# A change to a kernel

A Trainium2 kernel in raw Bass. Each change is traced through the code before it is run; then its result is given, and at the end why.

## The inputs

From the reference program:

~~~python
kernel_name = 'mk_flamingo_gated_d2_seqx_r4_66d0e7'
~~~

The reference program's inputs, by name, type and shape:

~~~text
x: float32 [16, 128, 1024]
ctx_4096: float32 [16, 128, 1024]
mask_1x1xSxS2_bk0: bool [1, 1, 128, 128]
g_xattn: float32 [2]
g_ffn: float32 [2]
L0_xattn_Wq: float32 [512, 128]
L0_xattn_Wk: float32 [512, 128]
L0_xattn_Wv: float32 [512, 128]
L0_xattn_Wo: float32 [128, 512]
L0_xattn_bo: float32 [128]
L0_xattn_g: float32 [1, 128, 1]
L0_ffn_Wb: float32 [1024, 1024]
L0_ffn_bias: float32 [1024]
L0_ffn_Wr: float32 [8, 1024]
L0_ffn_A: float32 [8, 16, 1024]
L0_ffn_Bm: float32 [8, 1024, 16]
L1_xattn_Wq: float32 [1024, 4096]
L1_xattn_Wk: float32 [1024, 1024]
L1_xattn_Wv: float32 [1024, 1024]
L1_xattn_Wo: float32 [4096, 1024]
L1_ffn_weight: float32 [1024, 1024]
L1_ffn_bias: float32 [1024]
L1_ffn_gate_w: float32 [8, 1024]
L1_ffn_in_channel_scale: float32 [8, 1024]
L1_ffn_out_channel_scale: float32 [8, 1024]
~~~

## The kernel

This version passes the check below. Parts that the changes do not touch are left out, as marked.

~~~python
from contextlib import ExitStack
import math
import numpy as np
import concourse.bass as bass
from concourse import mybir
F32 = mybir.dt.float32
F32R = mybir.dt.float32r
U8 = mybir.dt.uint8
U32 = mybir.dt.uint32
ALU = mybir.AluOpType
ACT = mybir.ActivationFunctionType
AX = mybir.AxisListType
P = 128
BANK = 512
FIRST = 1
BATCH, SEQ, DM = 16, 128, 1024
KT = DM // P
EPS = 1e-5
SPLIT = (("hi", "hi"), ("hi", "lo"), ("lo", "hi"))
def linear_attention_moe_stage(nc, x_in, c_in, WqT, WkT, Wv, WoT, bo, g_norm, gate_x, gate_f, WbT, bias, AT, WrT,
# ... lines 21 to 26 left out
    with ExitStack() as ctx:
# ... lines 28 to 40 left out
        ident, ones = sb("ident", [P, P]), sb("ones", [P, P])
# ... lines 42 to 44 left out
        bo_sb, sc, tgf = sb("bo", [P, 1]), sb("sc", [P, 1]), sb("tgf", [P, 1])
        tgx, gn = sb("tgx", [P, 1]), sb("gn", [P, 1])
        tgb = sb("tgb", [P, DM])
        x_sb = [sb(f"xin{i}", [P, DM]) for i in range(2)]
# ... lines 49 to 60 left out
        o_sb = sb("o_sb", [P, DM])
        ss, rn = sb("ss", [P, KT]), sb("rn", [P, KT])
        t_sb = sb("t_sb", [P, DM])
        x1, x1b = sb("x1", [P, DM]), sb("x1b", [P, DM])
        sq = x1
# ... lines 66 to 75 left out
        raw = [t_sb, x1, x1b, x2]
        p_k = ps("k", DM)
# ... lines 78 to 80 left out
        p_g = ps("g", BANK)
# ... lines 82 to 86 left out
        S = {n: sem(n) for n in names.split()}
# ... lines 88 to 90 left out
        LN = {n: {k: sem(f"ln_{n}_{k}") for k in ("moments", "rstd", "done")} for n in ("x", "1", "2")}
# ... lines 92 to 128 left out
        def _(sp):
            for name in ("ctxT_free", "xnT_free", "x2_free"):
                sp.sem_inc(S[name], 1)
            small = ((bo_sb, bo), (gn, g_norm), (tgx, gate_x), (tgf, gate_f), (tgb, bias), (prio_sb, prio),
# ... lines 133 to 138 left out
            for i in range(W_CHUNKS):
# ... lines 140 to 142 left out
                sp.dma_start(raw[i % 4][:, 0:src.shape[1]], src).then_inc(w_land[i % 4], 16)
                if i < 2:
                    sp.dma_start(c_sb[i][:, :], c_in[i]).then_inc(c_land[i], 16)
                    sp.dma_start(x_sb[i][:, :], x_in[i]).then_inc(x_land[i], 16)
            def body(z):
                if z.att:
                    sp.wait_ge(S["tr_out"], FIRST + z.unit(("ctx", 1)) + 1)
                    sp.dma_start(tview(ctxT_out, z.s), cT[:, :, :]).then_inc(S["ctxT_st"], 16)
                if z.ffn and z.c != BATCH - 1 and z.c != BATCH:
                    sp.wait_ge(S["x1_done"], FIRST + z.s)
                    sp.dma_start(x_sb[1 - z.par][:, :], batch(x_in, z.s + 1)).then_inc(x_land[1 - z.par], 16)
                    sp.dma_start(c_sb[1 - z.par][:, :], batch(c_in, z.s + 1)).then_inc(c_land[1 - z.par], 16)
                if z.ffn:
                    sp.wait_ge(S["x2_done"], FIRST + z.s)
                    sp.dma_start(batch(x_out, z.s - 1), x2[:, :]).then_inc(S["x2_st"], 16)
                if z.att:
                    sp.wait_ge(S["ctxT_st"], z.s * 16 + 16)
                    sp.sem_inc(S["ctxT_free"], 1)
                if z.ffn:
                    sp.wait_ge(S["tr_out"], FIRST + z.unit(("n", 1)) + 1)
# ... lines 163 to 165 left out
                    sp.wait_ge(S["xnT_st"], z.s * 16)
                    sp.sem_inc(S["xnT_free"], 1)
            steps(sp, body)
            for n in ("ctxT_st", "x2_st", "xnT_st"):
                sp.wait_ge(S[n], 16 * BATCH)
# ... lines 171 to 177 stand in the diff
            def lo(part, src, view=lambda t: t):
                return nc.gpsimd.tensor_tensor(view(part["lo"][:, :]), src, view(part["hi"][:, :]).bitcast(F32),
                                               ALU.subtract)
            nc.gpsimd.memset(eps[:, :], EPS).then_inc(S["const_pool"], 1)
            nc.gpsimd.memset(half_neg[:, :], -0.5).then_inc(S["const_pool"], 1)
            nc.gpsimd.memset(ones[:, :], 1.0).then_inc(S["const_pool"], 1)
            nc.gpsimd.memset(ident[:, :], 0.0).then_inc(S["const_pool"], 1)
            pool.wait_ge(S["const_pool"], FIRST + 4)
            nc.gpsimd.affine_select(out=ident[:, :], in_=ident[:, :], compare_op=ALU.not_equal, fill=1.0,
                                    base=0, pattern=[[-1, P]], channel_multiplier=1).then_inc(S["const_pool"], 1)
            pool.wait_ge(S["const_in"], 16 * 11)
            pool.wait_ge(S["const_act"], FIRST + 2)
            nc.gpsimd.tensor_scalar(tgb[:, :], tgb[:, :], tgf[:, 0:1], None, ALU.mult).then_inc(S["const_pool"], 1)
            nc.gpsimd.tensor_scalar(sc[:, :], tgx[:, :], gn[:, 0:1], math.sqrt(SEQ), ALU.mult, ALU.mult)\
                .then_inc(S["const_pool"], 1)
            for i in range(W_CHUNKS):
                pool.wait_ge(S["w_hi"], FIRST + i + 1)
                if i < 2:
                    lo((wq, wk)[i], raw[i][:, 0:HID]).then_inc(S["w_lo"], 1)
                else:
                    nc.gpsimd.tensor_tensor(wb["lo"][:, i - 2, :], raw[i % 4][:, :],
                                            wb["hi"][:, i - 2, :].bitcast(F32), ALU.subtract).then_inc(S["w_lo"], 1)
            pool.wait_ge(S["const_pool"], FIRST + 7)
            def rstd(n, b):
                st, mv, rs = ln[n]
                sems = LN[n]
                pool.wait_ge(sems["moments"], FIRST + 4 * b + 4)
                pool.wait_ge(sems["done"], FIRST + b)
                nc.gpsimd.tensor_tensor(rs[:, :], mv[:, 1:2], eps[:, :], ALU.add).then_inc(sems["rstd"], 1)
                pool.wait_ge(sems["rstd"], FIRST + 2 * b + 1)
                nc.gpsimd.tensor_tensor(rs[:, :], rs[:, :], half_neg[:, 0:1], ALU.pow).then_inc(sems["rstd"], 1)
            def prepare(b, par):
                rstd("x", b)
                pool.wait_ge(S["in_hi"], FIRST + 2 * b + 1)
                lo(cc, c_sb[par][:, :]).then_inc(S["in_lo"], 1)
                pool.wait_ge(S["in_hi"], FIRST + 2 * b + 2)
                lo(xn, xn_f[:, :]).then_inc(S["in_lo"], 1)
            prepare(0, 0)
            def body(z):
                s = z.s
                def q_norm(r):
                    pool.wait_ge(S["qrec_done"], FIRST + z.at(KT, r + 1))
                    nc.gpsimd.tensor_tensor(heads(qs[r % 4][:, :]), heads(qs[r % 4][:, :]), spread(qrec[r % 2][:, :], DH),
                                            ALU.mult).then_inc(S["qnorm"], 1)
                if z.ffn:
                    pool.wait_ge(S["ss_out"], FIRST + s)
                    nc.gpsimd.tensor_tensor(rn[:, :], ss[:, :], half_neg[:, :], ALU.pow).then_inc(S["ss_pow"], 1)
                    pool.wait_ge(S["ss_pow"], FIRST + s)
                    pool.wait_ge(S["xnT_free"], FIRST + s - 1)
                    nc.gpsimd.tensor_tensor(diag[:, :, :], ident[:, :].rearrange("p (o n) -> p o n", o=1)
                                            .to_broadcast([P, KT, P]), spread(rn[:, :], P), ALU.mult)\
# ... lines 229 to 238 stand in the diff
                    rstd("1", s - 1)
                if z.att:
                    q_norm(2)
                if z.ffn:
                    pool.wait_ge(S["x1_done"], FIRST + s)
                    nc.gpsimd.tensor_tensor(x1b[:, :], x1[:, :], tgb[:, :], ALU.add).then_inc(S["x1b_done"], 1)
                if z.att:
                    q_norm(3)
                    q_norm(4)
                if z.ffn:
                    pool.wait_ge(S["xT_hi"], FIRST + s)
                    nc.gpsimd.tensor_tensor(xT["lo"][:, :, :], xT_f[:, :, :], xT["hi"][:, :, :].bitcast(F32),
                                            ALU.subtract).then_inc(S["xT_lo"], 1)
                if z.att:
                    for r in range(5, KT):
                        q_norm(r)
                if z.ffn:
# ... lines 256 to 269 stand in the diff
            act.wait_ge(S["const_in"], 16 * 11)
            A(tgx[:, :], tgx[:, :], ACT.Tanh).then_inc(S["const_act"], 1)
            A(tgf[:, :], tgf[:, :], ACT.Tanh).then_inc(S["const_act"], 1)
            act.wait_ge(S["avo_done"], FIRST + 1)
            A(avo[:, :, :], p_k[:, :].rearrange("p (h o) -> p h o", h=H), ACT.Copy).then_inc(S["const_act"], 1)
            for i in range(W_CHUNKS):
                act.wait_ge(w_land[i % 4], 16 * (i // 4) + 16)
                if i < 2:
                    A((wq, wk)[i]["hi"][:, :], raw[i][:, 0:HID], ACT.Copy).then_inc(S["w_hi"], 1)
                else:
                    A(wb["hi"][:, i - 2, :], raw[i % 4][:, :], ACT.Copy).then_inc(S["w_hi"], 1)
            act.wait_ge(S["const_pool"], FIRST + 7)
            def prepare(b, par, half):
                act.wait_ge(c_land[par], 16 * half + 16)
                act.wait_ge(S["k_proj"], FIRST + b * MT)
                A(cc["hi"][:, :], c_sb[par][:, :], ACT.Copy).then_inc(S["in_hi"], 1)
                act.wait_ge(LN["x"]["done"], FIRST + b + 1)
                act.wait_ge(S["q_proj"], FIRST + b * KT)
                A(xn["hi"][:, :], xn_f[:, :], ACT.Copy).then_inc(S["in_hi"], 1)
            prepare(0, 0, 0)
            def body(z):
                s = z.s
                def copy_out(name):
# ... lines 293 to 302 left out
                    A(dst, t3, ACT.Copy).then_inc(S["tr_out"], 1)
                def k_exp(m):
                    act.wait_ge(S["kmax_done"], FIRST + z.at(MT, m + 1))
                    A(ke[:, m, :], p_k[:, :], ACT.Exp, bias=kneg[:, m:m + 1], accum_out=ksum[:, m:m + 1])\
                        .then_inc(S["kexp"], 1)
                def q_exp(r):
                    act.wait_ge(S["qsub"], FIRST + z.at(KT, r + 1))
                    A(qs[r % 4][:, :], qs[r % 4][:, :], ACT.Exp).then_inc(S["qexp"], 1)
                if z.att:
# ... lines 312 to 315 left out
                    act.wait_ge(S["w2_out"], FIRST + s)
                for r in range(KT):
                    if z.att:
# ... lines 319 to 325 left out
                    if z.ffn and r == 4:
                        act.wait_ge(S["lora_done"], FIRST + s - 1)
                        act.wait_ge(S["xT_lo"], FIRST + s - 1)
                        act.wait_ge(S["in_lo"], FIRST + (z.at(2, 2) if z.att else 2 * s))
                        copy_out(("x", 0))
                        copy_out(("x", 1))
                        act.wait_ge(S["tr_out"], FIRST + z.unit(("x", 1)) + 1)
                        act.wait_ge(S["y_done"], FIRST + s - 1)
                        A(xT["hi"][:, :, :], xT_f[:, :, :], ACT.Copy).then_inc(S["xT_hi"], 1)
                    if z.ffn and r == 5:
                        act.wait_ge(S["route_max"], FIRST + s)
                        A(ex[:, :], p_g[:, ER:ER + NE], ACT.Exp, bias=sm[:, 0:1]).then_inc(S["route_exp"], 1)
                if z.att:
# ... lines 339 to 343 left out
                if z.ffn:
# ... lines 345 to 347 left out
                if z.att:
                    for r in range(6, KT):
                        act.wait_ge(S["k_used"], FIRST + z.at(KT, r - 1))
                        copy_out(("k", r))
                    if z.c != BATCH - 1:
                        prepare(s + 1, 1 - z.par, z.half + (1 if z.par else 0))
# ... lines 354 to 366 stand in the diff
                for k in ("moments", "done"):
                    dve.sem_inc(LN[n][k], 1)
            V = nc.vector
            def norm(n, src, dst, b, free):
                st, mv, rs = ln[n]
                sems = LN[n]
# ... lines 373 to 376 left out
                dve.wait_ge(sems["done"], FIRST + b)
                dve.sem_inc(sems["moments"], 1)
                V.bn_aggr(mv[:, :], st[:, :, :]).then_inc(sems["moments"], 1)
            def norm_apply(n, src, dst, b):
                st, mv, rs = ln[n]
                dve.wait_ge(LN[n]["rstd"], FIRST + 2 * b + 2)
                V.tensor_scalar(dst[:, :], src[:, :], mv[:, 0:1], rs[:, 0:1], ALU.subtract, ALU.mult)\
                    .then_inc(LN[n]["done"], 1)
            def prepare(b, par, half):
                dve.wait_ge(x_land[par], 16 * half + 16)
                norm("x", x_sb[par], xn_f, b, None)
            def prepare_apply(b, par, ffn=0):
                dve.wait_ge(S["in_lo"], FIRST + 2 * b)
                if not isinstance(ffn, int) or ffn > 0:
                    dve.wait_ge(S["xT_lo"], FIRST + ffn)
                    dve.wait_ge(S["lora_done"], FIRST + ffn)
                norm_apply("x", x_sb[par], xn_f, b)
            prepare(0, 0, 0)
            prepare_apply(0, 0)
            def body(z):
                s = z.s
                def k_max(m):
                    dve.wait_ge(S["k_proj"], FIRST + z.at(MT, m + 1))
                    dve.wait_ge(S["kexp"], FIRST + z.at(MT, m))
                    V.tensor_reduce(kneg[:, m:m + 1], p_k[:, :], AX.X, ALU.max, negate=True)\
                        .then_inc(S["kmax_done"], 1)
                def q_shift(r):
                    dve.wait_ge(S["q_proj"], FIRST + z.at(KT, r + 1))
                    dve.wait_ge(S["qsub"], FIRST + z.at(KT, r))
                    V.tensor_reduce(qmax[:, :], heads(p_q[:, :]), AX.X, ALU.max).then_inc(S["qmax_done"], 1)
                    dve.wait_ge(S["qmax_done"], FIRST + z.at(KT, r + 1))
                    if r >= 4:
                        dve.wait_ge(S["tr_done"], FIRST + z.unit(("q", r - 4)) + 1)
                    V.tensor_tensor(heads(qs[r % 4][:, :]), heads(p_q[:, :]), spread(qmax[:, :], DH), ALU.subtract)\
                        .then_inc(S["qsub"], 1)
                def q_total(r):
                    dve.wait_ge(S["qexp"], FIRST + z.at(KT, r + 1))
                    dve.wait_ge(S["qrec_done"], FIRST + z.at(KT, r))
                    V.tensor_reduce(qsum[:, :], heads(qs[r % 4][:, :]), AX.X, ALU.add).then_inc(S["qsum_done"], 1)
                    dve.wait_ge(S["qsum_done"], FIRST + z.at(KT, r + 1))
                    dve.wait_ge(S["qnorm"], FIRST + z.at(KT, max(r - 1, 0)))
# ... lines 418 to 443 stand in the diff
                        tiny(0)
                        V.tensor_reduce(sm[:, 0:1], p_g[:, ER:ER + NE], AX.X, ALU.max, negate=True)\
                            .then_inc(S["route_max"], 1)
                        dve.wait_ge(S["route_exp"], FIRST + s)
                        V.tensor_reduce(sm[:, 1:2], ex[:, :], AX.X, ALU.max).then_inc(S["route_step"], 1)
                        tiny(1)
                        V.scalar_tensor_tensor(out=tmp[:, :], in0=ex[:, :], scalar=sm[:, 1:2], in1=prio_sb[:, :],
                                               op0=ALU.is_equal, op1=ALU.mult).then_inc(S["route_step"], 1)
# ... lines 452 to 457 left out
                        V.scalar_tensor_tensor(out=rt[:, :], in0=sel[:, :], scalar=-4.0, in1=ex[:, :],
                                               op0=ALU.mult, op1=ALU.add).then_inc(S["route_step"], 1)
# ... lines 460 to 462 left out
                        V.scalar_tensor_tensor(out=tmp[:, :], in0=rt[:, :], scalar=sm[:, 3:4], in1=prio_sb[:, :],
                                               op0=ALU.is_equal, op1=ALU.mult).then_inc(S["route_step"], 1)
# ... lines 465 to 467 left out
                        V.scalar_tensor_tensor(out=sel[:, :], in0=prio_sb[:, :], scalar=sm[:, 4:5], in1=sel[:, :],
                                               op0=ALU.is_equal, op1=ALU.add).then_inc(S["route_step"], 1)
                        V.tensor_tensor(sm[:, 5:6], sm[:, 1:2], sm[:, 3:4], ALU.add).then_inc(S["route_step"], 1)
                        tiny(10)
                        V.reciprocal(sm[:, 6:7], sm[:, 5:6]).then_inc(S["route_step"], 1)
                        V.tensor_tensor(rt[:, :], ex[:, :], sel[:, :], ALU.mult).then_inc(S["route_step"], 1)
                        tiny(12)
                        V.tensor_scalar(rt[:, :], rt[:, :], sm[:, 6:7], 2.0, ALU.mult, ALU.mult)\
# ... lines 476 to 478 left out
                        V.tensor_tensor(h_sb[:, :].rearrange("p (e r) -> p e r", e=NE),
                                        p_g[:, 0:ER].rearrange("p (e r) -> p e r", e=NE), spread(rt[:, :], R),
                                        ALU.mult).then_inc(S["h_done"], 1)
                    if z.ffn and r == 6:
                        dve.wait_ge(S["h_turned"], FIRST + s)
                        dve.wait_ge(S["y_done"], FIRST + s - 1)
                        V.tensor_copy(hT[:, :], p_g[:, 2 * P:3 * P]).then_inc(S["hT_out"], 1)
                if z.att:
                    q_total(KT - 1)
                    dve.wait_ge(S["w2_out"], FIRST + s)
                    dve.wait_ge(S["kexp"], FIRST + z.at(MT, MT))
                    V.reciprocal(krec[:, :], ksum[:, :]).then_inc(S["krec_done"], 1)
                if z.ffn:
                    dve.wait_ge(S["y_done"], FIRST + s)
                    dve.wait_ge(S["x1b_done"], FIRST + s)
                    dve.wait_ge(S["x2_free"], FIRST + s - 1)
                    V.scalar_tensor_tensor(out=x2[:, :], in0=p_y[:, :], scalar=tgf[:, 0:1], in1=x1b[:, :],
                                           op0=ALU.mult, op1=ALU.add).then_inc(S["x2_done"], 1)
# ... lines 497 to 499 left out
                if z.att:
# ... lines 501 to 505 left out
                    V.scalar_tensor_tensor(out=w2[:, :, :], in0=p_g[:, :].rearrange("p (m o) -> p m o", m=MT),
                                           scalar=DH ** -0.5, in1=spread(krec[:, :], P), op0=ALU.mult, op1=ALU.mult)\
                        .then_inc(S["w2_out"], 1)
            steps(dve, body)
        @block.tensor
        def _(pe):
# ... lines 512 to 514 left out
            M, T = nc.tensor.matmul, nc.tensor.transpose
# ... lines 516 to 521 left out
            pe.wait_ge(S["const_act"], FIRST + 3)
            def body(z):
                s = z.s
                def turn(name):
# ... lines 526 to 528 left out
                    if not (z.fresh and i < 2):
                        pe.wait_ge(S["tr_out"], FIRST + u - 1)
                    for m in range(4):
                        k = 4 * r + m
                        src = {"ctx": lambda: c_sb[z.par][:, k * P:(k + 1) * P],
                               "q": lambda: qs[r % 4][:, m * P:(m + 1) * P],
                               "k": lambda: ke[:, m, r * P:(r + 1) * P],
                               "x": lambda: t_sb[:, k * P:(k + 1) * P],
                               "n": lambda: t_sb[:, k * P:(k + 1) * P]}[kind]()
                        mm = T(p_tr[i % 2][:, m * P:(m + 1) * P], src, ident[:, :])
                    mm.then_inc(S["tr_done"], 1)
                def k_project(m):
                    if m == 0:
                        pe.wait_ge(S["in_lo"], FIRST + z.at(2, 1))
                        pe.wait_ge(S["o_out"], FIRST + s)
                    else:
                        pe.wait_ge(S["kexp"], FIRST + z.at(MT, m))
                    for h in range(2):
                        for n, (a, b) in enumerate(SPLIT):
                            mm = M(p_k[:, h * BANK:(h + 1) * BANK], wk[a][:, m * P:(m + 1) * P],
                                   cc[b][:, h * BANK:(h + 1) * BANK], start=(n == 0), stop=(n == 2))
                    mm.then_inc(S["k_proj"], 1)
                def q_project(r):
                    if r == 0:
                        pe.wait_ge(S["in_lo"], FIRST + z.at(2, 2))
                    pe.wait_ge(S["qsub"], FIRST + z.at(KT, r))
                    for n, (a, b) in enumerate(SPLIT):
                        mm = M(p_q[:, :], xn[a][:, r * P:(r + 1) * P], wq[b][:, :], start=(n == 0), stop=(n == 2))
                    mm.then_inc(S["q_proj"], 1)
                def base(ks):
                    for k in ks:
                        for h in range(2):
                            for n, (a, b) in enumerate(SPLIT):
                                M(p_y[:, h * BANK:(h + 1) * BANK], xT[a][:, k, :], wb[b][:, k, h * BANK:(h + 1) * BANK],
                                  start=(k == 0 and n == 0), stop=False)
                def gather(r):
# ... lines 565 to 576 stand in the diff
                    turn(("ctx", 1))
                for r in range(KT):
# ... lines 579 to 586 stand in the diff
                            mm = M(p_y[:, h * BANK:(h + 1) * BANK], ones[:, :], diag[:, 4 * h:4 * h + 4, :],
                                   start=True, stop=True)
                        mm.then_inc(S["spread_done"], 1)
                    if z.att and r >= 2:
                        pe.wait_ge(S["qnorm"], FIRST + z.at(KT, r - 1))
                        turn(("q", r - 2))
                    if z.ffn and r == 4:
                        pe.wait_ge(LN["1"]["done"], FIRST + s)
                        turn(("x", 0))
                        turn(("x", 1))
                    if z.ffn and r == 5:
                        pe.wait_ge(S["tr_out"], FIRST + z.unit(("x", 1)) + 1)
                        pe.wait_ge(S["ss_out"], FIRST + s)
                        for k in range(KT):
# ... lines 601 to 619 stand in the diff
                               start=False, stop=True)
                    mm.then_inc(S["y_done"], 1)
                if z.att:
                    pe.wait_ge(S["qnorm"], FIRST + z.at(KT, KT))
                    turn(("q", KT - 1))
                    pe.wait_ge(S["kexp"], FIRST + z.at(MT, MT))
# ... lines 626 to 629 left out
                if z.ffn:
                    pe.wait_ge(LN["2"]["done"], FIRST + s)
                    turn(("n", 0))
                    turn(("n", 1))
                if z.att:
# ... lines 635 to 639 left out
                    for h in range(H):
                        half = slice(DH * (h % 2), DH * (h % 2) + DH)
                        mm = M(p_g[half, (h // 2) * P:(h // 2 + 1) * P], g_sb[:, h * DH:(h + 1) * DH], avo[:, h, :],
                               start=True, stop=True)
                    mm.then_inc(S["w2_done"], 1)
                    pe.wait_ge(S["w2_out"], FIRST + s + 1)
                    pe.wait_ge(S["tr_out"], FIRST + z.unit(("q", KT - 1)) + 1)
                    for h in range(2):
                        for m in range(MT):
                            mm = M(p_k[:, h * BANK:(h + 1) * BANK], w2[:, m, :], qT[:, m, h * BANK:(h + 1) * BANK],
# ... lines 650 to 652 left out
def gqa_stage(nc, x_in, xnT, ctxT, mask, gate, Wq, Wk, Wv, Wo, cos_t, sin_t, x_out):
    HD, NH, NKV = 128, 32, 8
    G = NH // NKV
    NB = BANK // SEQ
    NGRP = BATCH // NB
    CAP = 30.0
    SCALE = 0.08838834764831845 / CAP
    NR = 1 + G
    NU = NB * (DM // BANK)
    HALVES = 2
    with ExitStack() as ctx:
# ... lines 664 to 669 left out
        operands = {"xn": [P, KT, BANK], "cx": [P, KT, BANK], "wq": [P, KT, G * HD],
                    "wkv": [P, KT, HD],
                    "wo": [P, G, DM],
# ... lines 673 to 677 left out
        with ExitStack() as given_back:
            parts = {n: {"raw": given_back.enter_context(nc.sbuf_tensor(f"g_{n}_raw", shape, F32))}
                     for n, shape in operands.items()}
        for n, shape in operands.items():
            parts[n]["lo"] = sb(n + "_lo", shape, F32R)
        for n, shape in operands.items():
            parts[n]["hi"] = sb(n + "_hi", shape, F32R)
        xn, cx, wq, wkv, wo, q, k, v, at = (parts[n] for n in ("xn", "cx", "wq", "wkv", "wo", "q", "k", "v", "at"))
        prob = [parts["prob0"], parts["prob1"]]
# ... lines 687 to 693 stand in the diff
        mf = rot_b[:, 0:SEQ]
        empty = rot_b[:, SEQ:2 * SEQ]
        sees = rot_b[:, 2 * SEQ:3 * SEQ]
        keep = sb("keep", [P, SEQ])
        ident, ones = sb("ident", [P, P]), sb("ones", [P, P])
# ... lines 699 to 705 left out
        const_pe, const_act = sem("const_pe"), sem("const_act")
        land = {n: [sem(f"{n}_land{i}") for i in range(HALVES)] for n in ("xn", "cx", "wq", "wo")}
        wkv_land = sem("wkv_land")
        xn_hi, cx_hi, wq_hi, wkv_hi, wo_hi = (sem(n + "_hi") for n in ("xn", "cx", "wq", "wkv", "wo"))
# ... lines 710 to 713 left out
        v_hi, v_lo = sem("v_hi"), sem("v_lo")
        rot_mul, rot_done, rot_hi, rot_lo = sem("rot_mul"), sem("rot_done"), sem("rot_hi"), sem("rot_lo")
        s_done, tanh_done, exp_done, masked = sem("s_done"), sem("tanh_done"), sem("exp_done"), sem("masked")
        prob_hi, prob_lo = sem("prob_hi"), sem("prob_lo")
# ... lines 718 to 723 left out
        res_src = x_in.rearrange("(g b) t d -> g t b d", b=NB)
        res_dst = x_out.rearrange("(g b) t d -> g t b d", b=NB)
# ... lines 726 to 763 left out
        def _(sp):
            def load_halves(name, buf, src):
                for i in range(HALVES):
                    sp.dma_start(half(name, i)(buf["raw"]), half(name, i)(src)).then_inc(land[name][i], 16)
# ... lines 768 to 771 left out
            def load_wkv(src, j):
                sp.dma_start(wkv["raw"][:, :, :], one(src, j)).then_inc(wkv_land, 16)
# ... lines 774 to 782 left out
            def body(z):
                n = z.n
                if not z.last:
                    sp.wait_ge(qk_proj, FIRST + n * NR + NR)
# ... lines 787 to 800 left out
                if not z.last:
                    sp.wait_ge(qk_proj, FIRST + (n + 1) * NR + 1)
# ... lines 803 to 810 left out
        def subtract_hi(engine, buf, view):
            return engine.tensor_tensor(view(buf["lo"]), view(buf["raw"]), view(buf["hi"]).bitcast(F32), ALU.subtract)
        @block.gpsimd
        def _(pool):
            for done in (const_pool, xn_lo, wo_lo, rot_done, rot_lo, prob_lo, at_lo, wq_lo[0]):
                pool.sem_inc(done, 1)
            nc.gpsimd.memset(ones[:, :], 1.0).then_inc(const_pool, 1)
            nc.gpsimd.memset(ident[:, :], 0.0).then_inc(const_pool, 1)
            pool.wait_ge(const_pool, FIRST + 2)
            nc.gpsimd.affine_select(out=ident[:, :], in_=ident[:, :], compare_op=ALU.not_equal, fill=1.0,
                                    base=0, pattern=[[-1, P]], channel_multiplier=1).then_inc(const_pool, 1)
            def xn_split(g):
                for i in range(HALVES):
                    for m in range(2):
                        pool.wait_ge(xn_hi, FIRST + g * 4 + 2 * i + m + 1)
                        subtract_hi(nc.gpsimd, xn, part("xn", i, m)).then_inc(xn_lo, 1)
            def wq_split(n):
                for m in range(2):
                    pool.wait_ge(wq_hi, FIRST + n * 4 + m + 1)
                    subtract_hi(nc.gpsimd, wq, part("wq", 0, m)).then_inc(wq_lo[0], 1)
            def wo_split(n, m):
                pool.wait_ge(wo_hi, FIRST + n * 4 + m + 1)
                subtract_hi(nc.gpsimd, wo, part("wo", m // 2, m % 2)).then_inc(wo_lo, 1)
            def rotated(n, i):
                buf, view = (k, lambda t: t[:, :]) if i == 0 else (q, lambda t: t[:, i - 1, :])
                pool.wait_ge(rot_mul, FIRST + n * NR + i + 1)
                dst = view(buf["raw"])
                nc.gpsimd.tensor_tensor(dst, dst, rot_b[:, :], ALU.add).then_inc(rot_done, 1)
                pool.wait_ge(rot_hi, FIRST + n * NR + i + 1)
                subtract_hi(nc.gpsimd, buf, view).then_inc(rot_lo, 1)
            xn_split(0)
            wq_split(0)
            for i in range(NR):
                rotated(0, i)
            def body(z):
                n = z.n
                def prob_split(b):
                    pool.wait_ge(prob_hi, FIRST + n * NB + b + 1)
                    subtract_hi(nc.gpsimd, prob[b % 2], lambda t: t[:, :]).then_inc(prob_lo, 1)
# ... lines 850 to 856 stand in the diff
                if z.group_end:
                    xn_split(z.g + 1)
                attn_split(1)
                prob_split(3)
                attn_split(2)
# ... lines 862 to 872 stand in the diff
            for done in (const_act, xn_hi, cx_hi, wq_hi, wo_hi, wkv_hi, rot_hi, vT_out, tanh_done, exp_done, prob_hi,
                         at_hi, v_hi):
                act.sem_inc(done, 1)
            A = nc.scalar.activation
            act.wait_ge(const_in, 64)
            A(tg[:, :], tg[:, :], ACT.Tanh).then_inc(const_act, 1)
            act.wait_ge(const_pool, FIRST + 1)
            A(ones_r[:, :], ones[:, :], ACT.Copy).then_inc(const_act, 1)
            def round_hi(buf, view):
                return A(view(buf["hi"]), view(buf["raw"]), ACT.Copy)
            def quarters(name, buf, count, done, which):
                for m in which:
                    loads = 2 if name in ("xn", "cx") else 1
                    act.wait_ge(land[name][m // 2], 16 * loads * count)
                    round_hi(buf, part(name, m // 2, m % 2)).then_inc(done, 1)
# ... lines 888 to 890 left out
            def rot_round(n, i):
                buf, view = (k, lambda t: t[:, :]) if i == 0 else (q, lambda t: t[:, i - 1, :])
                act.wait_ge(rot_done, FIRST + n * NR + i + 1)
                round_hi(buf, view).then_inc(rot_hi, 1)
            def value_out(n):
                act.wait_ge(v_proj, FIRST + n + 1)
                A(vT[:, :], p_proj[1][:, :], ACT.Copy).then_inc(vT_out, 1)
            wkv_round(1)
            quarters("cx", cx, 1, cx_hi, range(4))
            quarters("wq", wq, 1, wq_hi, range(4))
            quarters("xn", xn, 1, xn_hi, range(4))
            rot_round(0, 0)
            wkv_round(2)
            for i in range(1, NR):
                rot_round(0, i)
            value_out(0)
            def body(z):
                n = z.n
                def softmax(b):
# ... lines 910 to 916 stand in the diff
                    A(e, e, ACT.Exp, scale=CAP).then_inc(exp_done, 1)
                def softmax_hi(b):
                    act.wait_ge(masked, FIRST + n * NB + b + 1)
                    round_hi(prob[b % 2], lambda t: t[:, :]).then_inc(prob_hi, 1)
# ... lines 921 to 930 stand in the diff
                softmax(1)
                softmax_hi(1)
                if not z.last:
                    wkv_round(2 * n + 3)
                    if z.group_end:
                        quarters("xn", xn, z.g + 2, xn_hi, range(4))
                attn_hi(0)
                softmax(2)
                softmax_hi(2)
                attn_hi(1)
                if z.group_end:
                    quarters("cx", cx, z.g + 2, cx_hi, range(4))
                softmax(3)
                softmax_hi(3)
                attn_hi(2)
                if not z.last:
                    quarters("wq", wq, n + 2, wq_hi, range(4))
                attn_hi(3)
                for i in range(NR):
                    if not z.last:
# ... lines 951 to 958 stand in the diff
        @block.vector
        def _(dve):
            for done in (const_dve, cx_lo, wkv_lo, rot_mul, y_added, masked, rsum_done, attn_done, v_lo,
                         wq_lo[1]):
                dve.sem_inc(done, 1)
# ... lines 964 to 972 left out
            V.tensor_tensor(keep[:, :], keep[:, :], empty, ALU.add).then_inc(const_dve, 1)
            V.tensor_tensor(cos_q[:, :], cos_k[:, :], sees, ALU.mult).then_inc(const_dve, 1)
            V.tensor_tensor(sin_q[:, :], sin_k[:, :], sees, ALU.mult).then_inc(const_dve, 1)
            dve.wait_ge(const_act, FIRST + 1)
            dve.wait_ge(const_dve, FIRST + 7)
            def cx_split(g):
                for m in range(4):
                    dve.wait_ge(cx_hi, FIRST + g * 4 + m + 1)
                    subtract_hi(V, cx, part("cx", m // 2, m % 2)).then_inc(cx_lo, 1)
            def wkv_split(count):
                dve.wait_ge(wkv_hi, FIRST + count)
                subtract_hi(V, wkv, lambda t: t[:, :, :]).then_inc(wkv_lo, 1)
            def wq_split(n):
                for m in range(2):
                    dve.wait_ge(wq_hi, FIRST + n * 4 + m + 3)
                    subtract_hi(V, wq, part("wq", 1, m)).then_inc(wq_lo[1], 1)
            def rotate(n, i):
                src = p_proj[i % 2]
                a = k["raw"][:, :] if i == 0 else q["raw"][:, i - 1, :]
                cos, sin = (cos_k, sin_k) if i == 0 else (cos_q, sin_q)
                mid = P // 2
                dve.wait_ge(qk_proj, FIRST + n * NR + i + 1)
                dve.wait_ge(rot_done, FIRST + n * NR + i)
                if i == 0:
                    dve.wait_ge(s_done, FIRST + n * NB)
                def w(t, lo_, hi_):
                    return t[lo_:hi_, :].rearrange("p (o t) -> p o t", o=1).to_broadcast([hi_ - lo_, NB, SEQ])
# ... lines 1000 to 1010 left out
            for i in range(1, NR):
                rotate(0, i)
            def add_output(n_out, u):
# ... lines 1014 to 1018 left out
                V.scalar_tensor_tensor(out=r, in0=p_y[u % 2][:, :], scalar=tg[:, 0:1], in1=r,
                                       op0=ALU.mult, op1=ALU.add).then_inc(y_added, 1)
            def body(z):
                n = z.n
                def add(*units):
# ... lines 1024 to 1026 left out
                def mask_probs(b):
                    e = prob[b % 2]["raw"][:, :]
                    dve.wait_ge(exp_done, FIRST + n * NB + b + 1)
                    V.tensor_tensor(heads(e), heads(e), keep[:, :].rearrange("p (o t) -> p o t", o=1)
                                    .to_broadcast([P, G, SEQ]), ALU.mult).then_inc(masked, 1)
                def normalise(b):
                    dve.wait_ge(sum_done, FIRST + n * NB + b + 1)
                    if b == 0:
                        dve.wait_ge(rot_done, FIRST + (n + 1) * NR)
                    dve.wait_ge(attn_done, FIRST + n * NB + b)
                    V.reciprocal(rsum[:, :], p_sum[:, :]).then_inc(rsum_done, 1)
                    dve.wait_ge(rsum_done, FIRST + n * NB + b + 1)
                    dve.wait_ge(pv_done, FIRST + n * NB + b + 1)
                    V.tensor_tensor(at["raw"][:, :, bcols(b)], heads(p_pv[:, :]), heads(rsum[:, :]), ALU.mult)\
                        .then_inc(attn_done, 1)
                if not z.first:
                    dve.wait_ge(res_in, 16 * z.res_group + 16)
                add(0)
# ... lines 1045 to 1050 stand in the diff
                add(2)
                mask_probs(2)
                add(3)
                if not z.last and not z.group_end:
                    wkv_split(2 * n + 3)
                normalise(1)
                add(4)
# ... lines 1058 to 1061 left out
                add(5)
                normalise(2)
                add(6, 7)
                if not z.last:
                    wq_split(n + 1)
                normalise(3)
                if not z.last:
# ... lines 1069 to 1075 stand in the diff
                add_output(NGRP * NKV - 1, u)
        @block.tensor
        def _(pe):
            for done in (const_pe, qk_proj, v_proj, v_turned, s_done, sum_done, pv_done, y_done):
                pe.sem_inc(done, 1)
            M, T = nc.tensor.matmul, nc.tensor.transpose
# ... lines 1082 to 1085 left out
            M(p_s[0][:, 0:SEQ], ones[:, :], keep[:, :], start=True, stop=True).then_inc(const_pe, 1)
            pe.wait_ge(const_dve, FIRST + 7)
            pe.wait_ge(const_act, FIRST + 2)
            def projection(bank, w, cols, x):
                for i in range(KT):
                    for t, (a, b) in enumerate(SPLIT):
                        mm = M(bank[:, :], w[a][:, i, cols], x[b][:, i, :],
                               start=(i == 0 and t == 0), stop=(i == KT - 1 and t == 2))
                return mm
            def project(n):
                pe.wait_ge(wkv_lo, FIRST + 2 * n + 1)
                pe.wait_ge(rot_mul, FIRST + n * NR)
# ... lines 1098 to 1101 left out
                for h in range(G):
                    if h >= 1:
                        pe.wait_ge(rot_mul, FIRST + n * NR + h)
                    projection(p_proj[(h + 1) % 2], wq, slice(h * HD, (h + 1) * HD), xn).then_inc(qk_proj, 1)
                pe.wait_ge(wkv_lo, FIRST + 2 * n + 2)
                pe.wait_ge(rot_mul, FIRST + n * NR + G)
                projection(p_proj[1], wkv, slice(0, HD), cx).then_inc(v_proj, 1)
            def turn_value(n):
                pe.wait_ge(vT_out, FIRST + n + 1)
                pe.wait_ge(attn_done, FIRST + n * NB)
                for b in range(NB):
                    mm = T(p_pv[:, bcols(b)], vT[:, bcols(b)], ident[:, :])
                mm.then_inc(v_turned, 1)
            def scores(n, b):
                if b == 0:
                    pe.wait_ge(rot_lo, FIRST + (n + 1) * NR)
                pe.wait_ge(tanh_done, FIRST + n * NB + max(b - 1, 0))
                for t, (p, r) in enumerate(SPLIT):
                    mm = M(heads(p_s[b % 2][:, :]), k[p][:, bcols(b)], q[r][:, :, bcols(b)],
# ... lines 1121 to 1130 stand in the diff
                for t, (p, r) in enumerate(SPLIT):
                    mm = M(p_pv[:, :], v[p][:, bcols(b)], prob[b % 2][r][:, :], start=(t == 0), stop=(t == 2))
                mm.then_inc(pv_done, 1)
            def output(n, u):
                b, half_ = u // 2, u % 2
                if u == 0:
                    pe.wait_ge(wo_lo, FIRST + (n + 1) * 4)
                if half_ == 0:
                    pe.wait_ge(at_lo, FIRST + n * NB + b + 1)
                pe.wait_ge(y_added, FIRST + n * NU + max(u - 1, 0))
                for h in range(G):
                    for t, (p, r) in enumerate(SPLIT):
                        mm = M(p_y[u % 2][:, :], at[p][:, h, bcols(b)], wo[r][:, h, half_ * BANK:(half_ + 1) * BANK],
                               start=(h == 0 and t == 0), stop=(h == G - 1 and t == 2))
                mm.then_inc(y_done, 1)
            def attend(n, first=False):
                def out(*units):
                    if not first:
# ... lines 1149 to 1156 stand in the diff
                out(2)
                scores(n, 2)
                out(3)
                values(n, 1)
                out(4)
                scores(n, 3)
# ... lines 1163 to 1176 left out
def sign_ffn_stage(nc, x_in, gate, signW, bias, gate_wT, in_scale, out_scale, x_out):
    NE = 8
    with ExitStack() as ctx:
# ... lines 1180 to 1195 left out
        x_sb = [sb(f"x{i}", [P, DM]) for i in range(4)]
# ... lines 1197 to 1244 left out
        def _(sp):
# ... lines 1246 to 1249 left out
            sp.dma_start(tgb[:, :], bias).then_inc(const_in, 16)
            sp.dma_start(tg[:, :], gate).then_inc(const_in, 16)
            for i in range(4):
                sp.dma_start(x_sb[i][:, :], x_in[i]).then_inc(x_in_s[i], 16)
# ... lines 1254 to 1257 left out
            def step(q, c, more):
# ... lines 1259 to 1262 left out
                if more:
                    sp.wait_ge(xb_done, FIRST + q * 4 + c + 1)
                    sp.dma_start(x_sb[c][:, :], batch(x_in, q * 4 + c + 4)).then_inc(x_in_s[c], 16)
# ... lines 1266 to 1273 left out
        def _(pool):
            for done in (const_pool, rstd_done, xs_lo, xb_done, out_ready):
                pool.sem_inc(done, 1)
# ... lines 1277 to 1280 left out
            nc.gpsimd.affine_select(out=ident[:, :], in_=ident[:, :], compare_op=ALU.not_equal, fill=1.0,
                                    base=0, pattern=[[-1, P]], channel_multiplier=1).then_inc(const_pool, 1)
            pool.wait_ge(gate_done, FIRST + 1)
            pool.wait_ge(const_in, 80)
            nc.gpsimd.tensor_scalar(tgb[:, :], tgb[:, :], tg[:, 0:1], None, ALU.mult).then_inc(const_pool, 1)
# ... lines 1286 to 1541 left out
~~~

## The check

Each version is built for the chip and then run in the instruction-level simulator with its race detector on. The run must end, and the outputs must be finite and agree with the reference within bounds. A version can fail by a data race, a semaphore race, a deadlock, NaN or inf, wrong values, a read of memory that it has not written, or a refusal by the build. The simulator fills memory that was never written with NaN and refuses most reads of bytes that still belong to an earlier tile. The race detector takes semaphore waits and drains, with what follows from them, as order. Queue order serves between TensorE's matmuls and transposes, except in the row-tile case below; on another engine it does not order a compute instruction's write after an earlier compute instruction's read, whatever the distance. It also counts as data races, when nothing orders them, two engines on one PSUM bank and 32-partition quadrant, reads included; two matmuls from different row tiles of one tiling mode into one bank and quadrant; and two Pool instructions in which different Q7 cores both read or both write the same 16 partitions, the cores being counted from each operand's start partition. A wait on an engine's compute instruction covers its earlier compute instructions. Most reads of SBUF or PSUM bytes last written under another tensor's name are refused, padding included.

## Change 1, to the kernel above

~~~diff
--- before.py
+++ after.py
@@ -171,7 +171,7 @@
         @block.gpsimd
         def _(pool):
             for name in ("const_pool", "w_lo", "in_lo", "qnorm", "ss_pow",
-                         "diag_done", "x1_done", "x1b_done", "xT_lo", "sq_done"):
+                         "diag_done", "x1b_done", "xT_lo"):
                 pool.sem_inc(S[name], 1)
             for n in LN:
                 pool.sem_inc(LN[n]["rstd"], 1)
@@ -229,10 +229,6 @@
                         .then_inc(S["diag_done"], 1)
                 if z.att:
                     q_norm(0)
-                if z.ffn:
-                    pool.wait_ge(S["t_done"], FIRST + s)
-                    nc.gpsimd.tensor_tensor(x1[:, :], x_sb[1 - z.par][:, :], t_sb[:, :], ALU.add)\
-                        .then_inc(S["x1_done"], 1)
                 if z.att:
                     q_norm(1)
                 if z.ffn:
@@ -256,14 +252,10 @@
                     rstd("2", s - 1)
                 if z.att and z.c != BATCH - 1:
                     prepare(s + 1, 1 - z.par)
-                if z.att:
-                    pool.wait_ge(S["o_out"], FIRST + s + 1)
-                    pool.wait_ge(LN["1"]["done"], FIRST + s)
-                    nc.gpsimd.tensor_tensor(sq[:, :], o_sb[:, :], o_sb[:, :], ALU.mult).then_inc(S["sq_done"], 1)
             steps(pool, body)
         @block.scalar
         def _(act):
-            for name in ("const_act", "w_hi", "in_hi", "tr_out", "kexp", "qexp", "xT_hi",
+            for name in ("const_act", "sq_done", "w_hi", "in_hi", "tr_out", "kexp", "qexp", "xT_hi",
                          "route_exp", "g_out", "o_out"):
                 act.sem_inc(S[name], 1)
             A = nc.scalar.activation
@@ -354,13 +346,15 @@
                     act.wait_ge(S["k_used"], FIRST + z.at(KT, KT))
                     A(g_sb[:, :], p_g[:, :], ACT.Copy).then_inc(S["g_out"], 1)
                     act.wait_ge(S["out_done"], FIRST + s + 1)
+                    act.wait_ge(LN["1"]["done"], FIRST + s)
+                    act.wait_ge(S["x1b_done"], FIRST + s)
+                    A(sq[:, :], p_k[:, :], ACT.Square, bias=bo_sb[:, 0:1]).then_inc(S["sq_done"], 1)
                     act.wait_ge(S["t_done"], FIRST + s)
-                    act.wait_ge(S["sq_done"], FIRST + s)
                     A(o_sb[:, :], p_k[:, :], ACT.Identity, bias=bo_sb[:, 0:1]).then_inc(S["o_out"], 1)
             steps(act, body)
         @block.vector
         def _(dve):
-            for name in ("kmax_done", "qmax_done", "qsub", "qsum_done", "qrec_done", "ss_out", "t_done",
+            for name in ("kmax_done", "qmax_done", "qsub", "qsum_done", "qrec_done", "ss_out", "t_done", "x1_done",
                          "route_max", "route_step", "h_done", "hT_out", "krec_done", "x2_done", "w2_out"):
                 dve.sem_inc(S[name], 1)
             for n in LN:
@@ -418,26 +412,31 @@
                     V.reciprocal(qrec[r % 2][:, :], qsum[:, :]).then_inc(S["qrec_done"], 1)
                 def tiny(k):
                     dve.wait_ge(S["route_step"], FIRST + z.before(13, k))
-                if z.ffn:
-                    dve.wait_ge(S["ss_done"], FIRST + s)
-                    dve.wait_ge(S["ss_pow"], FIRST + s - 1)
-                    V.tensor_scalar(ss[:, :], p_g[:, 0:KT], 1e-24, None, ALU.max).then_inc(S["ss_out"], 1)
                 for r in range(KT):
                     if z.att:
                         if r % 2 == 0:
                             k_max(r // 2)
+                    if z.ffn and r == 0:
+                        dve.wait_ge(S["ss_done"], FIRST + s)
+                        dve.wait_ge(S["ss_pow"], FIRST + s - 1)
+                        V.tensor_scalar(ss[:, :], p_g[:, 0:KT], 1e-24, None, ALU.max).then_inc(S["ss_out"], 1)
+                    if z.att:
                         q_shift(r)
                         if r >= 1:
                             q_total(r - 1)
-                    if z.ffn and r == 0:
+                    if z.ffn and r == 1:
                         dve.wait_ge(S["spread_done"], FIRST + s)
+                        dve.wait_ge(S["o_out"], FIRST + s)
                         dve.wait_ge(S["x1_done"], FIRST + s - 1)
                         V.scalar_tensor_tensor(out=t_sb[:, :], in0=o_sb[:, :], scalar=sc[:, 0:1], in1=p_y[:, :],
                                                op0=ALU.mult, op1=ALU.mult).then_inc(S["t_done"], 1)
-                    if z.ffn and r == 1:
+                        dve.wait_ge(S["t_done"], FIRST + s)
+                        V.tensor_tensor(x1[:, :], x_sb[1 - z.par][:, :], t_sb[:, :], ALU.add)\
+                            .then_inc(S["x1_done"], 1)
+                    if z.ffn and r == 2:
                         dve.wait_ge(S["x1_done"], FIRST + s)
                         norm("1", x1, t_sb, s - 1, None)
-                    if z.ffn and r == 2:
+                    if z.ffn and r == 3:
                         norm_apply("1", x1, t_sb, s - 1)
                     if z.ffn and r == 5:
                         dve.wait_ge(S["lora_done"], FIRST + s)
@@ -565,12 +564,6 @@
                     pe.wait_ge(S["tr_out"], FIRST + z.unit(("k", r)) + 1)
                     M(p_g[:, :], cT[:, r, :], keT[r % 2][:, :], start=(r == 0), stop=(r == KT - 1))\
                         .then_inc(S["k_used"], 1)
-                if z.ffn:
-                    pe.wait_ge(S["sq_done"], FIRST + s)
-                    pe.wait_ge(S["w2_out"], FIRST + s)
-                    for r in range(KT):
-                        mm = M(p_g[:, r:r + 1], sq[:, r * P:(r + 1) * P], ones[:, 0:1], start=True, stop=True)
-                    mm.then_inc(S["ss_done"], 1)
                 if z.att:
                     pe.wait_ge(c_land[z.par], 16 * z.half + 16)
                     turn(("ctx", 0))
@@ -579,8 +572,15 @@
                     if z.att:
                         if r % 2 == 0:
                             k_project(r // 2)
+                    if z.ffn and r == 0:
+                        pe.wait_ge(S["sq_done"], FIRST + s)
+                        pe.wait_ge(S["w2_out"], FIRST + s)
+                        for i in range(KT):
+                            mm = M(p_g[:, i:i + 1], sq[:, i * P:(i + 1) * P], ones[:, 0:1], start=True, stop=True)
+                        mm.then_inc(S["ss_done"], 1)
+                    if z.att:
                         q_project(r)
-                    if z.ffn and r == 0:
+                    if z.ffn and r == 1:
                         pe.wait_ge(S["diag_done"], FIRST + s)
                         pe.wait_ge(S["x2_done"], FIRST + s - 1)
                         for h in range(2):
@@ -601,19 +601,18 @@
                             mm = M(p_g[:, 0:ER + NE], xT_f[:, k, :], ar[:, k, :], start=(k == 0), stop=(k == KT - 1))
                         mm.then_inc(S["lora_done"], 1)
                         pe.wait_ge(S["t_done"], FIRST + s)
+                    if z.ffn and r == 6:
                         pe.wait_ge(S["xT_lo"], FIRST + s)
-                        base(range(0, 2))
-                    if z.ffn and r == 6:
-                        base(range(2, 4))
+                        base(range(0, 3))
                         pe.wait_ge(S["h_done"], FIRST + s)
                         T(p_g[:, 2 * P:3 * P], h_sb[:, :], ident[:, :]).then_inc(S["h_turned"], 1)
                     if z.ffn and r == 7:
-                        base(range(4, 6))
+                        base(range(3, 5))
                 if z.att:
                     pe.wait_ge(S["qnorm"], FIRST + z.at(KT, KT - 1))
                     turn(("q", KT - 2))
                 if z.ffn:
-                    base(range(6, 8))
+                    base(range(5, 8))
                     pe.wait_ge(S["hT_out"], FIRST + s)
                     for h in range(2):
                         mm = M(p_y[:, h * BANK:(h + 1) * BANK], hT[:, :], bm[:, h * BANK:(h + 1) * BANK],
@@ -687,7 +686,7 @@
         res = sb("res", [P, NB, DM])
         rot_b = sb("rot_b", [P, BANK])
         rsum = rot_b
-        vT = prob[0]["raw"]
+        vT = prob[1]["raw"]
         cos_k, sin_k = sb("cos_k", [P, SEQ]), sb("sin_k", [P, SEQ])
         cos_q, sin_q = sb("cos_q", [P, SEQ]), sb("sin_q", [P, SEQ])
         m8 = sb("m8", [P, SEQ // 4], U32)
@@ -850,7 +849,6 @@
                 def attn_split(b):
                     pool.wait_ge(at_hi, FIRST + n * NB + b + 1)
                     subtract_hi(nc.gpsimd, at, lambda t: t[:, :, bcols(b)]).then_inc(at_lo, 1)
-                prob_split(0)
                 prob_split(1)
                 attn_split(0)
                 prob_split(2)
@@ -862,11 +860,11 @@
                 if not z.last:
                     wq_split(n + 1)
                 attn_split(3)
-                for i in range(NR):
+                for i, pieces in enumerate(((0,), (1, 2), (3,), (), ())):
                     if not z.last:
                         rotated(n + 1, i)
-                    if i < 4:
-                        wo_split(n, i)
+                    for m in pieces:
+                        wo_split(n, m)
             steps(pool, body)
         @block.scalar
         def _(act):
@@ -910,7 +908,7 @@
                     e = prob[b % 2]["raw"][:, :]
                     act.wait_ge(s_done, FIRST + n * NB + b + 1)
                     act.wait_ge(pv_done, FIRST + n * NB + max(b - 1, 0))
-                    if b == 0:
+                    if b == 1:
                         act.wait_ge(v_turned, FIRST + n + 1)
                     A(e, p_s[b % 2][:, :], ACT.Tanh, scale=SCALE).then_inc(tanh_done, 1)
                     act.wait_ge(tanh_done, FIRST + n * NB + b + 1)
@@ -921,10 +919,10 @@
                 def attn_hi(b):
                     act.wait_ge(attn_done, FIRST + n * NB + b + 1)
                     round_hi(at, lambda t: t[:, :, bcols(b)]).then_inc(at_hi, 1)
+                softmax(0)
                 act.wait_ge(v_turned, FIRST + n + 1)
                 act.wait_ge(pv_done, FIRST + n * NB)
                 A(v["raw"][:, :], p_pv[:, :], ACT.Copy).then_inc(v_hi, 1)
-                softmax(0)
                 act.wait_ge(v_hi, FIRST + 2 * n + 1)
                 round_hi(v, lambda t: t[:, :]).then_inc(v_hi, 1)
                 softmax_hi(0)
@@ -951,8 +949,8 @@
                         rot_round(n + 1, i)
                         if i == 1:
                             wkv_round(2 * n + 4)
-                    if i < 4:
-                        quarters("wo", wo, n + 1, wo_hi, (i,))
+                    if i < 2:
+                        quarters("wo", wo, n + 1, wo_hi, (2 * i, 2 * i + 1))
                 if not z.last:
                     value_out(n + 1)
             steps(act, body)
@@ -1045,6 +1043,8 @@
                 mask_probs(0)
                 dve.wait_ge(v_hi, FIRST + 2 * n + 2)
                 subtract_hi(V, v, lambda t: t[:, :]).then_inc(v_lo, 1)
+                dve.wait_ge(prob_hi, FIRST + n * NB + 1)
+                subtract_hi(V, prob[0], lambda t: t[:, :]).then_inc(v_lo, 1)
                 add(1)
                 mask_probs(1)
                 normalise(0)
@@ -1069,7 +1069,7 @@
                     dve.wait_ge(attn_done, FIRST + (n + 1) * NB)
                     for i in range(NR):
                         rotate(n + 1, i)
-                        if i == 1:
+                        if i == 2:
                             wkv_split(2 * n + 4)
             steps(dve, body)
             for u in range(NU):
@@ -1121,10 +1121,11 @@
                            start=(t == 0), stop=(t == 2))
                 mm.then_inc(s_done, 1)
             def values(n, b):
-                pe.wait_ge(prob_lo, FIRST + n * NB + b + 1)
+                if b == 0:
+                    pe.wait_ge(v_lo, FIRST + 2 * n + 2)
+                else:
+                    pe.wait_ge(prob_lo, FIRST + n * (NB - 1) + b)
                 pe.wait_ge(attn_done, FIRST + n * NB + b)
-                if b == 0:
-                    pe.wait_ge(v_lo, FIRST + n + 1)
                 for t, r in enumerate(("hi", "lo")):
                     mm = M(p_sum[:, :], ones_r[:, :], prob[b % 2][r][:, :], start=(t == 0), stop=(t == 1))
                 mm.then_inc(sum_done, 1)
@@ -1149,8 +1150,8 @@
                         for u in units:
                             output(n - 1, u)
                 out(0)
+                scores(n, 0)
                 turn_value(n)
-                scores(n, 0)
                 scores(n, 1)
                 out(1)
                 values(n, 0)
~~~

### Trace

**Step 1. Hunks.**
- Pool init drops `x1_done` and `sq_done`.
- The Pool add into `x1` goes. The Pool multiply into `sq` goes, with its waits `o_out` and `LN["1"]["done"]`.
- ScalarE init gains `sq_done`. A `Square` of `p_k` into `sq` (`sq = x1`) is added before the `o_sb` write.
- VectorE init gains `x1_done`. The `ss` read of `p_g` moves into r==0, `t_sb` plus the `x1` add to r==1, norm 1 to r==2, its apply to r==3.
- TensorE: the `ss` matmuls move behind `k_project(0)`, the spread to r==1, and `base` is re-cut as 0-3, 3-5, 5-8 with the `xT_lo` wait at r==6.
- Second stage: `vT` becomes `prob[1]["raw"]`. Pool loses `prob_split(0)`, VectorE does it and counts `v_lo`.
- `wo` quarters and splits are regrouped. The `v_turned` wait moves to b==1, and `softmax(0)` goes before the `v` copy.
- `wkv_split` moves to i==2. `values` waits are recounted, and `scores(n, 0)` goes before `turn_value`.

**Step 2. Initial counts.** Each stage treats a semaphore that it waits for with `FIRST` as starting at FIRST = 1. `sq_done` now gets its first 1 from ScalarE, `x1_done` from VectorE. Pool no longer gives either, so each has one incrementing engine. At step 1, TensorE waits `sq_done` for 2: the initial 1 plus the Square of step 0. At step 16 it waits for 17, the Square of step 15.

**Step 3. Square into `x1`.** Which accesses of `x1` precede it? In step s: TensorE's `ss` matmuls, the VectorE add, `norm`, `norm_apply`, and Pool's `x1b`. ScalarE waits `act.wait_ge(LN["1"]["done"], FIRST + s)` and `act.wait_ge(S["x1b_done"], FIRST + s)`. Both reach 1+s in step s, so these readers are covered. At s=0 they pass at 1. Then what about `raw[1]`, which is also `x1`? Pool read it during the weight splits. `out_done` follows TensorE's `in_lo` wait in `k_project(0)`, and `in_lo` comes from Pool's `prepare`, later than all its weight splits. That orders the first write too.

**Step 4. Square operands.** The input is PSUM fp32, the bias a [P,1] in SBUF loaded under `const_in`, which ScalarE waited. The Trainium skill's ScalarE page lists Square among the functions, and the PSUM page allows ScalarE reads. (p_k + bo)² equals the old o². Both reads of `p_k` precede `o_out`, and `k_project(0)` waits `o_out` at 1+s before overwriting. No conflict on those banks.

**Step 5. `o_sb`.** Formerly VectorE's read was ordered through `sq_done`. That now comes before the `o_sb` write, so does anything order the read? The new line `dve.wait_ge(S["o_out"], FIRST + s)` does: step s-1 raised it to 1+s. For the overwrite, ScalarE waits `t_done` at 1+s, which covers the reading instruction. The dropped `sq_done` wait protected a Pool reader that is gone.

**Step 6. `x1` add on VectorE.** Lines: t_sb write `.then_inc(S["t_done"])`, `dve.wait_ge(S["t_done"], FIRST + s)`, then the add. The read-after-write on one engine has its semaphore. The earlier reader of these bytes is TensorE's `ss` matmul over `sq`. VectorE waited `spread_done`, issued later on TensorE and dependent through `diag_done`, `ss_pow`, `ss_out`, `ss_done`. Closed. `t_sb`'s earlier reader `turn(("n", 1))` is earlier on TensorE than the spread.

The SP load over `x_sb[1 - z.par]` waits `x1_done`, now the reader itself. The load over `c_sb[1 - z.par]` uses the same wait: TensorE's turn and its `in_lo` wait precede the spread, so the three readers are covered. Pool's `x1b` write follows VectorE's `x2` read of `x1b` in s-1 through `x1_done`.

**Step 7. `p_g` and `ss`.** TensorE waits `w2_out` at 1+s before writing columns 0:8. VectorE waits `ss_done`, and the LoRA matmuls wait `ss_out`. Between them q_project writes `p_q` and the spread writes `p_y`. Both accesses of that bank are ordered. `ss` is overwritten after `ss_pow` of s-1.

**Step 8. Cycle hunt, step s=1.**
- TensorE: ctx turns, k0, ss, q0, q1, spread, then k1, q2 and turn q0.
- VectorE: kmax0, ss, shift0, shift1, total0, t, x1, kmax1, shift2, total1, norm.
- Pool: `ss_out`, diag, q_norm(0), q_norm(1), rstd.

shift1 needs only q_project(1), which stands before the spread's `diag_done` wait. total1 needs q_norm(0), which needs total0 and diag, both available. At r==3, total2 needs two q_norms, and the apply needs `rstd("1")`, which stands before q_norm(2). TensorE at r==4 waits `LN["1"]["done"]`; the apply precedes shift4. At r==6, `xT_lo` needs q_norm(4), hence total4 at r==5, which waits for nothing TensorE issues after that point. No cycle. At s=16, without att, the same chain runs with the q work absent.

**Step 9. `base`.** Ranges 0..2, 3..4, 5..7 cover 8 once, and k==0 n==0 keeps start. `t_done` is still waited before `base`, so VectorE's read of `p_y` is finished. The h transpose still waits `h_done`.

**Step 10. `vT` on prob[1].** `value_out(n+1)` writes it after `attn_hi(3)` waited `attn_done` 1+4n+4, which follows `pv_done`, which follows `prob_lo` of b=3. Pool's, VectorE's and TensorE's uses of prob[1] are all behind it, even if its low part shares those bytes. `softmax(1)` waits `v_turned` before overwriting. `softmax(0)` writes prob[0] raw and needs only `pv_done` 1+4n, present in its wait.

**Step 11. Low part of prob[0].** VectorE waits `prob_hi` at 1+4n+1, after its own `masked`, so raw is written and rounded. The old low part was read by `values(n-1, 2)`; `v_hi` 1+2n+2 follows ScalarE's `pv_done` 1+4n. Pool's write at b=2 follows `softmax(2)`'s `pv_done` 1+4n+1. ScalarE's overwrite of raw at b=2 has that same wait.

**Step 12. Counts.** `v_lo` gives 2 per n. `values(n, 0)` waits 1+2n+2: 3, 5, and so on. Both increments are VectorE's. `prob_lo` gives 3 per n: n=0 waits 2, 3, 4; n=1 waits 5, 6, 7. These match `FIRST + n * (NB - 1) + b`. Pool's `prob_hi` waits remain 1+4n+b+1.

**Step 13. Reordered `scores(n, 0)`.** It writes `p_s[0]` after `tanh_done` 1+4n, so `softmax(2)` of n-1 has read it. `turn_value` writes `p_pv` after `attn_done`. ScalarE copies `p_pv` before `v_hi`, on which `v_lo` and hence `values(n, 0)` depend. VectorE stands at `prob_hi` before `add(1)`; ScalarE's `softmax_hi(0)` needs only `softmax(0)`, `turn_value` and `mask_probs(0)`. TensorE issues `turn_value` before waiting for later adds.

**Step 14. `wo` and `wkv`.** ScalarE order: rot0, wo 0,1; rot1, wkv, wo 2,3; rot2. Pool order: rotated0, wo0, rotated1, wo1, wo2, rotated2, wo3. wo2 needs `wo_hi` 1+4n+3, given after rot1, whose `rot_done` Pool already raised. In all, four pieces, also on the last n. VectorE's rotate(n+1, 2) needs q projection 1 and `rot_done` of 1; neither needs the second `wkv_lo`. The v projection does, and comes last on TensorE. The SP lines for `wo` loads are left out; their landing waits cover the same halves.

**Step 15. Weighing.** No fault was found in the printed lines. The riskiest new access is the Square into `x1`, closed by the `LN["1"]["done"]` and `x1b_done` waits; next is the `o_sb` read, closed by the added `o_out` wait. What remains is the left-out SP and alias lines. The forecast is a pass.

Verdict before the run: it passes the check (chance of passing: 88 in 100).

### Result

The version passed the check.

## Why change 1 passed

A near version failed with a data race:

~~~text
RaceCondition: Single-core race (core 0)
READ(a_o_sb) without proper synchronization with prior op WRITE(a_o_sb) which is Activation instruction #663, but this READ is only synchronized with Activation instructions through #662.
Prior Instruction I-1133 : ACT Activation wait:S[a_t_done]>=16 out=[dt.float32@a_o_sb_set:[[1024, 128], [1, 1024]]] in=[dt.float32@ap_k_set:[[1024, 128], [1, 1024]], dt.float32@a_bo_set:[[1, 128], [1, 1]], 1, 0] func=ActivationFunctionType.Identity  update:S[a_o_out]++1
[cut]
~~~

From that version to this one:

~~~diff
--- before.py
+++ after.py
@@ -427,4 +427,5 @@
                     if z.ffn and r == 1:
                         dve.wait_ge(S["spread_done"], FIRST + s)
+                        dve.wait_ge(S["o_out"], FIRST + s)
                         dve.wait_ge(S["x1_done"], FIRST + s - 1)
                         V.scalar_tensor_tensor(out=t_sb[:, :], in0=o_sb[:, :], scalar=sc[:, 0:1], in1=p_y[:, :],
~~~

The easiest place to break is VectorE's read of `o_sb` in the last step. Before the change, `sq_done` came from Pool, after `pool.wait_ge(S["o_out"], FIRST + s + 1)`, so `ss_done` implied that `o_sb` was written. Now ScalarE raises `sq_done` at the Square, before it writes `o_sb`. The chain `sq_done`, `ss_done`, `ss_out`, `ss_pow`, `diag_done`, `spread_done` therefore stops one ScalarE instruction short.

The near version differs only by lacking `dve.wait_ge(S["o_out"], FIRST + s)`. Its message names the Identity write #663 with the read synchronised through #662, likely the Square. The wait `S[a_t_done]>=16` is `FIRST + s` with s = 15, so the unordered read is that of s = 16. In steps with attention, `k_max(0)` already waits for `k_proj`, whose matmuls waited for `o_out` at 1+s; at s = 16 no such chain exists. The added line waits for 17, which only that `o_sb` write gives.

The reverse direction holds by ScalarE's `t_done` wait, and the Square into `x1` by its `LN["1"]["done"]` and `x1b_done` waits. The deciding rule is the check's: waits and what follows from them make order. The Trainium skill likewise has engines synchronise only through semaphores.

On a chip. No chip run of this version is shown, and a pass in the simulator leaves that open.

The trace in hindsight. The forecast was right, and step 5 decided it: it found that `sq_done` now precedes the `o_sb` write and closed the read with the `o_out` wait. It did not note that `k_proj` already orders that read in attention steps, so that the line is needed at s = 16.

Step 8 is false twice. "total1 needs q_norm(0)": `max(r - 1, 0)` is 0 for r = 1, so no q_norm of this step is needed. "total2 needs two q_norms": it is 1 for r = 2, so one is. Both true needs are weaker, so the absence of a cycle stands.

Step 14 leaned on left-out SP loads. The pass settles that doubt and the alias doubt in the simulator.

To carry over. When a semaphore's producer moves to another engine and ahead of a second write, recheck every reader that was ordered only through it, above all in the last pipeline step, where other chains are absent.
